# A change to a kernel

A Trainium2 kernel in Tile for eight cores. Each change is traced through the code before it is run; then its result is given, and at the end why.

## The inputs

From the reference program:

~~~python
kernel_name = 'mk_adj_resnorm_d2_adj_64_36567a'
def setup_float32(seed: int = 0):
    np.random.seed(seed)
    _w = jnp.asarray
    def _rec_inputs():
        import jax
        import jax.numpy as jnp
        _gk = jax.random.key(0)
        x = -0.0002928 + 1 * jax.random.normal(jax.random.fold_in(_gk, 1), (8, 2048, 64), jnp.float32)
        _w = (1.0 + jnp.arange(2048, dtype=jnp.float32)) ** -0.5
        _w = _w / _w.mean()
        _pij = jnp.clip(0.00390625 * _w[:, None] * _w[None, :], 0.0, 1.0)
        _a = jax.random.uniform(jax.random.fold_in(_gk, 2), (2048, 2048)) < _pij
        _a = jnp.logical_or(_a, jnp.swapaxes(_a, -1, -2))
        _a = jnp.logical_or(_a, jnp.eye(2048, dtype=bool))
        _af = _a.astype(jnp.float32)
        _af = _af / jnp.maximum(_af.sum(-1, keepdims=True), 1.0)
        adj = _af
        return x, adj
    x, adj = _rec_inputs()
    def _L0_gnn_setup():
        import jax, jax.numpy as jnp
        import numpy as np
        key = jax.random.key(0)
        ks = jax.random.split(key, 5)
        B, N, IN, OUT, K, D = (32, 2048, 64, 64, 3, 16)
        x = jax.random.normal(ks[0], (B, N, IN), dtype=jnp.float32)
        A = jax.random.uniform(ks[1], (N, N), dtype=jnp.float32)
        A = A / jnp.sum(A, axis=-1, keepdims=True)
        embedding = jax.random.normal(ks[2], (N, D), dtype=jnp.float32) * 0.3
        weight = jax.random.normal(ks[3], (D, K, IN, OUT), dtype=jnp.float32) * 0.1
        bias = jax.random.normal(ks[4], (D, OUT), dtype=jnp.float32) * 0.1
        return {'x': x, 'A': A, 'embedding': embedding, 'weight': weight, 'bias': bias}
    _L0_gnn_all = _L0_gnn_setup()
    _L0_gnn_in = {k: v for k, v in _L0_gnn_all.items() if k in ('embedding', 'weight', 'bias', )}
    del _L0_gnn_all
    def _L1_gnn_setup():
        import jax, jax.numpy as jnp
        import numpy as np
        CHEB_K = 3
        EMBED_DIM = 16
        DIM_IN = 64
        DIM_OUT = 64
        key = jax.random.key(0)
        k1, k2, k3, k4, k5 = jax.random.split(key, 5)
        B, N, C, D = (32, 2048, DIM_IN, EMBED_DIM)
        x = jax.random.normal(k1, (B, N, C), dtype=jnp.float32)
        node_embeddings = jax.random.normal(k2, (N, D), dtype=jnp.float32)
        lap = jax.random.normal(k3, (N, N), dtype=jnp.float32) / jnp.sqrt(jnp.float32(N))
        weights_pool = jax.random.normal(k4, (D, CHEB_K + 1, C, DIM_OUT), dtype=jnp.float32) * 0.05
        bias_pool = jax.random.normal(k5, (D, DIM_OUT), dtype=jnp.float32) * 0.05
        return {'x': x, 'node_embeddings': node_embeddings, 'lap': lap, 'weights_pool': weights_pool, 'bias_pool': bias_pool}
    _L1_gnn_all = _L1_gnn_setup()
    _L1_gnn_in = {k: v for k, v in _L1_gnn_all.items() if k in ('node_embeddings', 'weights_pool', 'bias_pool', )}
    del _L1_gnn_all
    return {
        "x": x,
        "adj": adj,
        "L0_gnn_embedding": _L0_gnn_in["embedding"],
        "L0_gnn_weight": _L0_gnn_in["weight"],
        "L0_gnn_bias": _L0_gnn_in["bias"],
        "L1_gnn_node_embeddings": _L1_gnn_in["node_embeddings"],
        "L1_gnn_weights_pool": _L1_gnn_in["weights_pool"],
        "L1_gnn_bias_pool": _L1_gnn_in["bias_pool"],
    }
def setup_inputs():
    return {k: jnp.asarray(v).astype(jnp.bfloat16) for k, v in setup_float32(0).items()}
~~~

## The kernel

This version passes the check below.

~~~python
from concourse import mybir
import concourse.bass as bass
from concourse.libnrt import PhysicalAddress, get_dma_mask_from_physical, logical_to_physical_core_id
from concourse.kernels.custom_comms.operand import DstId, remote_transfer
from concourse.masks import make_identity
BF = mybir.dt.bfloat16
F32 = mybir.dt.float32
ALU = mybir.AluOpType
AF = mybir.ActivationFunctionType
AX = mybir.AxisListType
GROUPS = [list(range(8))]
CHUNKS = [
    [(0, 32), (32, 32), (64, 32), (96, 32)],
    [(0, 32), (32, 32), (64, 16), (80, 16), (96, 16), (112, 16)],
]
ORDER = [
    "a0+2 A0 A1 B0 c0 B1 c1 a2+2 A2 n0 n1 B2 c2 m0 A3 m1 s0 n2 B3 c3 m2 k n3 w m3 s1 s2 s3",
    "a2+4 A2 m1 B2 c2 A3 B3 c3 n2 A4 m2 A5 n3 B4 c4 B5 c5 m3 n4 n5 m4 m5",
]
def input_shard_spec():
    return {}
class Kern:
    def __init__(self, tc, ins, outs, sb, ps):
        self.tc, self.nc, self.ins, self.out, self.sb, self.ps = tc, tc.nc, ins, outs[0], sb, ps
        self.flip = 0
    def evac(self, out, in_, scale=None, eng=None):
        nc = self.nc
        if eng is None:
            self.flip = (self.flip + 1) % 9
            eng = "s" if self.flip % 2 == 0 or self.flip == 1 else "v"
        if eng == "s":
            if scale is None:
                nc.scalar.copy(out, in_)
            else:
                nc.scalar.activation(out=out, in_=in_, func=AF.Copy, scale=scale)
        else:
            if scale is None:
                nc.vector.tensor_copy(out, in_)
            else:
                nc.vector.tensor_scalar(out=out, in0=in_, scalar1=scale, scalar2=None, op0=ALU.mult)
    def mm_bank(self):
        return self.ps.tile([128, 512], F32, name="mmb", tag="mm", bufs=4)
    def mm_bank_bf(self):
        return self.ps.tile([128, 1024], BF, name="mmt", tag="mm", bufs=4)
    def big_bank_bf(self):
        return self.ps.tile([128, 1024], BF, name="bigt", tag="big", bufs=4)
    def big_bank(self):
        return self.ps.tile([128, 512], F32, name="bigb", tag="big", bufs=4)
    def load(self):
        nc, sb, ins = self.nc, self.sb, self.ins
        t = lambda shape, name, dt=BF: sb.tile(shape, dt, name=name)
        self.e_all = t([128, 16, 16], "e_all")
        self.e_own = [t([128, 2, 16], "e_own0"), t([128, 2, 16], "e_own1")]
        self.bias = [t([128, 2, 64], "bias0"), t([128, 2, 64], "bias1")]
        self.a_sb = sb.tile([128, 2, 2048], BF, name="a_sb", tag="apt")
        self.x_all = sb.tile([128, 8192], BF, name="x_all", tag="xall")
        self.xo = sb.tile([128, 8, 2, 64], BF, name="xo")
        self.e_ownB = t([64, 2, 2, 16], "e_ownB")
        e0, e1 = ins["L0_gnn_embedding"], ins["L1_gnn_node_embeddings"]
        W0 = ins["L0_gnn_weight"].rearrange("d k i o -> d (k i) o")
        self.W1 = ins["L1_gnn_weights_pool"].rearrange("d k i o -> d (k i) o")
        xv = self.x_all[:].rearrange("p (b f) -> p b f", b=8)
        sync = nc.sync
        def x_part(b0, b1, eng):
            eng.dma_start(
                out=xv[:, b0:b1], in_=ins["x"][b0:b1].rearrange("b (j t) c -> j b (t c)", t=16)
            )
        def w0a(g):
            sync.dma_start(out=self.wr[32 * g : 32 * g + 16], in_=W0[:, 0:128, :])
        nc.scalar.dma_start(out=self.e_all[:], in_=e1.rearrange("(j t) d -> j t d", t=16))
        x_part(0, 1, nc.scalar)
        pid = nc.sync.partition_id()
        own = bass.ds(pid * 2, 2)
        A = ins["adj"].rearrange("(j t) m -> j t m", t=16)
        for q in range(2):
            sync.dma_start(out=self.a_sb[:, q : q + 1], in_=A[:, bass.ds(pid * 2 + q, 1), :])
        sync.dma_start(out=self.e_own[1][:], in_=e1.rearrange("(j t) d -> j t d", t=16)[:, own, :])
        sync.dma_start(out=self.e_own[0][:], in_=e0.rearrange("(j t) d -> j t d", t=16)[:, own, :])
        x_part(1, 2, sync)
        for g in range(2):
            w0a(g)
        x_part(2, 4, sync)
        x_part(4, 8, sync)
        for g in range(2, 4):
            w0a(g)
        for jp in range(2):
            sync.dma_start(
                out=self.e_ownB[:, jp], in_=e0.rearrange("(a j t) d -> a j t d", j=2, t=16)[:, jp, own, :]
            )
        sync.dma_start(
            out=self.xo[:], in_=ins["x"].rearrange("b (j t) c -> j b t c", t=16)[:, :, own, :]
        )
        for l, n in ((0, "L0_gnn_bias"), (1, "L1_gnn_bias_pool")):
            for g in range(4):
                sync.dma_start(
                    out=self.bias[l][32 * g : 32 * g + 16], in_=ins[n][:, :].unsqueeze(1).to_broadcast([16, 2, 64])
                )
        for g in range(4):
            for jp in range(2):
                r = 32 * g + 16 * jp
                sync.dma_start(out=self.wrB[r : r + 16, 64 * jp : 64 * jp + 64], in_=W0[:, 128:192, :])
    def load_W1A(self):
        for g in range(4):
            self.nc.sync.dma_start(out=self.wr[32 * g : 32 * g + 16], in_=self.W1[:, 0:128, :])
    def load_W1B(self):
        self.wrB1 = self.sb.tile([128, 128, 64], BF, name="wrB1", tag="wrB")
        for g in range(4):
            self.nc.sync.dma_start(out=self.wrB1[32 * g : 32 * g + 16], in_=self.W1[:, 128:256, :])
    def consts(self):
        nc, sb = self.nc, self.sb
        t = lambda shape, name, dt=BF: sb.tile(shape, dt, name=name)
        self.wr = t([128, 128, 64], "wr")
        wr = self.wr[:].rearrange("p k o -> p (k o)")
        nc.vector.memset(wr[:, :4096].bitcast(F32), 0.0)
        nc.vector.memset(wr[:, 0 : 64 * 65 : 65], 1.0)
        self.erep = [t([128, 2, 4, 32], "erep0"), t([128, 2, 4, 32], "erep1")]
        for l in (1, 0):
            nc.vector.memset(self.erep[l][:], 0.0)
            nc.vector.memset(self.erep[l][:, :, :, 16:17], 1.0)
        self.ident = t([128, 128], "ident")
        make_identity(nc, self.ident[:])
        nc.gpsimd.memset(wr[:, 4096:].bitcast(F32), 0.0)
        self.wrB = sb.tile([128, 128, 64], BF, name="wrB", tag="wrB")
        nc.gpsimd.memset(self.wrB[:].rearrange("p k o -> p (k o)").bitcast(F32), 0.0)
        self.xt = [t([128, 8, 2, 2, 64], "xt0"), t([128, 8, 2, 2, 64], "xt1")]
        self.cmat = t([128, 128], "cmat")
        nc.gpsimd.memset(self.cmat[:], 0.0)
        for q in range(2):
            nc.gpsimd.memset(self.cmat[64 * q : 64 * q + 64, 64 * q : 64 * q + 64], -1.0 / 64)
        nc.gpsimd.tensor_tensor(out=self.cmat[:], in0=self.cmat[:], in1=self.ident[:], op=ALU.add)
        nc.scalar.preload_act_table_set("natural_log_exp_and_others")
        self.eps = t([128, 1], "eps", F32)
        nc.vector.memset(self.eps[:], 1e-5)
        self.P = t([128, 2, 2048], "P")
        self.mx = t([128, 2, 5], "mx", F32)
        self.st = t([128, 2, 4], "smst", F32)
        nc.gpsimd.memset(self.mx[:, :, 4:5], 0.0)
        self.XA = [sb.tile([128, 128, 2, 8], BF, name="XA0", tag="XA"), None]
        self.XB = [sb.tile([128, 64, 2, 2, 8], BF, name="XB0", tag="XB"), None]
        nc.gpsimd.memset(self.XB[0][0:64, :, 1], 0.0)
        nc.gpsimd.memset(self.XB[0][64:128, :, 0], 0.0)
        self.WA = [sb.tile([128, 128, 2, 64], BF, name="WA0", tag="WA"), None]
        self.WB = [t([128, 64, 2, 64], "WB0"), t([128, 128, 2, 64], "WB1")]
        self.AT = t([128, 16, 2, 128], "AT")
        self.eT = [t([128, 2, 128], "eT0"), t([128, 2, 128], "eT1")]
        self.eTB = t([128, 2, 64], "eTB")
        self.eT_all = t([128, 2048], "eT_all")
    def embed_own(self, l):
        nc = self.nc
        rep = self.erep[l]
        p = self.big_bank_bf()
        for q in range(2):
            nc.tensor.transpose(
                p[:, 128 * q : 128 * q + 128], rep[:, q].rearrange("p g d -> p (g d)"), self.ident[:]
            )
        self.evac(self.eT[l][:].rearrange("p q j -> p (q j)"), p[:, 0:256], eng="s")
    def rep_own(self, l):
        self.nc.vector.tensor_copy(
            self.erep[l][:, :, :, 0:16], self.e_own[l][:].unsqueeze(2).to_broadcast([128, 2, 4, 16])
        )
    def rep_B0(self):
        self.erepB = self.sb.tile([64, 2, 4, 2, 16], BF, name="erepB")
        for q in range(2):
            self.nc.vector.tensor_copy(
                self.erepB[:, q], self.e_ownB[:, :, q].unsqueeze(1).to_broadcast([64, 4, 2, 16])
            )
    def embed_B0(self):
        nc, rep = self.nc, self.erepB
        p = self.mm_bank_bf()
        for q in range(2):
            nc.tensor.transpose(
                p[:, 64 * q : 64 * q + 64], rep[:, q].rearrange("a g j d -> a (g j d)"), self.ident[0:64, 0:64]
            )
        self.evac(self.eTB[:].rearrange("p q a -> p (q a)"), p[:, 0:128], eng="s")
    def embed_all(self):
        nc, sb = self.nc, self.sb
        rep = sb.tile([128, 16, 8, 16], BF, name="erepall", tag="t1all")
        nc.vector.tensor_copy(rep[:], self.e_all[:].unsqueeze(2).to_broadcast([128, 16, 8, 16]))
        for half in range(2):
            p = self.mm_bank_bf()
            for i in range(8):
                nc.tensor.transpose(
                    p[:, 128 * i : 128 * i + 128],
                    rep[:, 8 * half + i].rearrange("p g d -> p (g d)"),
                    self.ident[:],
                )
            self.evac(self.eT_all[:, 1024 * half : 1024 * half + 1024], p[:], eng="v")
    def adj_T(self, q, h, eng):
        p = self.mm_bank_bf()
        pv = p[:].rearrange("p (t j) -> p t j", t=8)
        for t in range(8):
            self.nc.tensor.transpose(pv[:, t], self.a_sb[:, q, 8 * h + t :: 16], self.ident[:])
        self.evac(self.AT[:, 8 * h : 8 * h + 8, q], pv, eng=eng)
    def scores(self, q, gs, bank):
        banks = []
        for g in gs:
            b = bank()
            self.nc.tensor.matmul(
                b[:],
                lhsT=self.eT[1][32 * g : 32 * g + 16, q, :],
                rhs=self.eT_all[32 * g : 32 * g + 16, 512 * g : 512 * g + 512],
                start=True, stop=True, tile_position=(32 * g, 0),
            )
            banks.append(b)
        return banks
    def softmax_max(self, q, gs, banks):
        for g, b in zip(gs, banks):
            self.nc.vector.reduce_max(out=self.mx[:, q, g : g + 1], in_=b[:], axis=AX.X)
    def softmax_shift(self, q):
        nc, st = self.nc, self.st
        nc.vector.reduce_max(out=st[:, q, 0:1], in_=self.mx[:, q], axis=AX.X)
        nc.vector.tensor_scalar(
            out=st[:, q, 0:1], in0=st[:, q, 0:1], scalar1=-1.0, scalar2=None, op0=ALU.mult
        )
        nc.scalar.activation(out=st[:, q, 1:2], in_=st[:, q, 0:1], func=AF.Exp)
    def softmax_exp(self, q, gs, banks):
        for g, b in zip(gs, banks):
            self.nc.scalar.activation(
                out=self.P[:, q, 512 * g : 512 * g + 512], in_=b[:], func=AF.Exp, bias=self.st[:, q, 0:1],
            )
    def softmax_step(self, q, step, kind, i, groups=4):
        gs = (0, 1) if step % 2 == 0 else (2, 3)
        e = "ssss" if step < 2 else "vvvv"
        if step == 2:
            self.softmax_shift(q)
        banks = self.scores(q, gs, self.big_bank)
        copies = self.unit(kind, i + step // 2, groups, e, (2, 3) if step % 2 == 0 else (0, 1))
        if step < 2:
            self.softmax_max(q, gs, banks)
        else:
            self.softmax_exp(q, gs, banks)
        for c in copies:
            c()
    def softmax_norm(self, q, eng):
        nc, st = self.nc, self.st
        nc.vector.tensor_scalar(
            out=self.P[:, q], in0=self.P[:, q], scalar1=st[:, q, 1:2], scalar2=None,
            op0=ALU.max, op1=ALU.add, accum_out=st[:, q, 2:3],
        )
        nc.vector.reciprocal(st[:, q, 3:4], st[:, q, 2:3])
        eng.tensor_scalar(
            out=self.P[:, q], in0=self.P[:, q], scalar1=st[:, q, 3:4], scalar2=None, op0=ALU.mult
        )
    def apt_T(self, q, h, eng):
        p = self.mm_bank_bf()
        pv = p[:].rearrange("p (t j) -> p t j", t=8)
        for t in range(8):
            m = 128 * (8 * h + t)
            self.nc.tensor.transpose(pv[:, t], self.P[:, q, m : m + 128], self.ident[:])
        return lambda: self.evac(self.PT[:, 8 * h : 8 * h + 8, q], pv, eng=eng)
    def wgen(self, l, raw, W, g, o, eng, rows=16):
        nc = self.nc
        b = self.big_bank()
        for k in range(2):
            nc.tensor.matmul(
                b[:, 256 * k : 256 * k + 256],
                lhsT=raw[32 * g : 32 * g + rows, :, o + k],
                rhs=self.eT[l][32 * g : 32 * g + rows].rearrange("p q j -> p (q j)"),
                start=True, stop=True, tile_position=(32 * g, 0),
            )
        return lambda: self.evac(
            W[:, :, :, o : o + 2].rearrange("p j q o -> p o q j"),
            b[:].rearrange("p (o q j) -> p o q j", o=2, q=2), eng=eng,
        )
    def wgen_B1(self, g, h, o, eng):
        nc = self.nc
        js = slice(64 * h, 64 * h + 64)
        b = self.big_bank()
        for k in range(4):
            nc.tensor.matmul(
                b[:, 128 * k : 128 * k + 128].rearrange("p (q j) -> p q j", q=2),
                lhsT=self.wrB1[32 * g : 32 * g + 16, :, o + k],
                rhs=self.eT[1][32 * g : 32 * g + 16, :, js],
                start=True, stop=True, tile_position=(32 * g, 0),
            )
        return lambda: self.evac(
            self.WB[1][:, js, :, o : o + 4].rearrange("p j q o -> p o q j"),
            b[:].rearrange("p (o q j) -> p o q j", o=4, q=2), eng=eng,
        )
    def wgen_B0(self, g, o, eng):
        nc = self.nc
        b = self.big_bank()
        for k in range(4):
            nc.tensor.matmul(
                b[:, 128 * k : 128 * k + 128],
                lhsT=self.wrB[32 * g : 32 * g + 32, :, o + k],
                rhs=self.eTB[32 * g : 32 * g + 32].rearrange("p q a -> p (q a)"),
                start=True, stop=True, tile_position=(32 * g, 0),
            )
        return lambda: self.evac(
            self.WB[0][:, :, :, o : o + 4].rearrange("p a q o -> p o q a"),
            b[:].rearrange("p (o q a) -> p o q a", o=4, q=2), eng=eng,
        )
    def unit(self, kind, i, groups=4, e="svsv", gs=range(4)):
        if kind == "A0":
            es = [self.wgen(0, self.wr, self.WA[0], g % groups, 8 * i + 2 * g, e[g], 17) for g in gs]
        elif kind == "B0":
            es = [self.wgen_B0(g, 16 * i + 4 * g, e[g]) for g in gs]
        elif kind == "B1":
            es = [self.wgen_B1(g, i // 4, 16 * (i % 4) + 4 * g, e[g]) for g in gs]
        else:
            es = [self.wgen(1, self.wr, self.WA[1], g, 8 * i + 2 * g, e[g], 17) for g in gs]
        return es
    def tick(self, n):
        self.count += n
        while self.plan and self.plan[0][0] <= self.count:
            self.plan.pop(0)[1]()
    def set_plan(self, fills, at, small):
        self.count = 0
        self.plan = sorted([*zip(at, fills, strict=True), *small], key=lambda p: p[0])
    def unit_now(self, *args):
        for copy_out in self.unit(*args):
            copy_out()
    def own_T(self, l, h):
        p = self.mm_bank_bf()
        pv = p[:].rearrange("p (q b j) -> p q b j", q=2, b=4)
        for q in range(2):
            for b in range(4):
                self.nc.tensor.transpose(
                    pv[:, q, b], self.xt[l][:, 4 * h + b, q].rearrange("p k c -> p (k c)"), self.ident[:]
                )
        for q in range(2):
            self.evac(
                self.XA[l][:, :, q, 4 * h : 4 * h + 4].rearrange("p j b -> p b j"), pv[:, q], eng="sv"[q]
            )
    def evac_T(self, dst, r0, bc, pv, js, eng="s"):
        for b2 in range(2):
            self.evac(
                dst[r0 : r0 + 64, js, :, 2 * bc + b2].rearrange("c j q -> c q j"),
                pv[64 * b2 : 64 * b2 + 64], eng=eng,
            )
    def evac_t2(self, l, bc, pv):
        for b2 in range(2):
            b = 2 * bc + b2
            src, x = pv[64 * b2 : 64 * b2 + 64], self.XA[l][0:64, :, :, b]
            if l == 1:
                pieces = [(self.XB[1][0:64, :, :, b].rearrange("c j q -> c q j"), src, x.rearrange("c j q -> c q j"))]
            else:
                pieces = [
                    (
                        self.XB[0][64 * jp : 64 * jp + 64, :, jp, :, b].rearrange("c a q -> c q a"),
                        src.rearrange("p q (a j) -> p j q a", j=2)[:, jp],
                        x.rearrange("c (a j) q -> c j q a", j=2)[:, jp],
                    )
                    for jp in range(2)
                ]
            for out, y, x0 in pieces:
                self.nc.vector.scalar_tensor_tensor(
                    out=out, in0=y, scalar=2.0, in1=x0, op0=ALU.mult, op1=ALU.subtract
                )
    def natural(self, l, rhs, parts):
        nc, tc, sb = self.nc, self.tc, self.sb
        t1 = sb.tile([128, 2, 2, 256], BF, name=f"t1own{l}", tag="t1own")
        every = sb.tile([128, 8, 2, 512], BF, name="t1all", tag="t1all")
        ps = {}
        with tc.collective(replica_groups=GROUPS, shared_outs=[every[:]], sems=2) as cc:
            for h, cols, qs in parts:
                if h not in ps:
                    ps[h] = [self.mm_bank(), self.mm_bank()]
                w = cols.stop - cols.start
                last = cols.stop == 256 and 1 in qs
                for t in range(16):
                    for q in qs:
                        nc.tensor.matmul(
                            ps[h][q][:, cols], lhsT=self.AT[:, t, q], rhs=rhs(h, cols, t),
                            start=t == 0, stop=t == 15,
                        )
                    if t == 15 and last:
                        for q in range(2):
                            self.evac(t1[:, h, q], ps[h][q][:, 0:256], eng="sv"[q])
                    self.tick(w * len(qs) / 256)
                if last:
                    self.send(cc, every[:, :, h], t1[:, h].rearrange("p q f -> p (q f)"), cc.sems[h])
                    nc.gpsimd.tensor_copy(
                        self.xt[l][:, 4 * h : 4 * h + 4, :, 1], t1[:, h].rearrange("p q (b c) -> p b q c", b=4)
                    )
        return every
    def send(self, cc, dst, src, sem):
        inc = cc.remote_dma_broadcast_einops(dst, src, remote_sem=sem, repeat="R p f -> S p R f")
        cc.wait_inc(sem, inc, acquire=[dst])
    def hop_T(self, lhs, right, done, parts=(slice(0, 128),)):
        nc = self.nc
        for js in parts:
            n = js.stop - js.start
            for bc in range(4):
                p = self.mm_bank()
                pv = p[:, 0 : 2 * n].rearrange("p (q j) -> p q j", q=2)
                for t in range(16):
                    nc.tensor.matmul(
                        pv, lhsT=lhs(bc, t), rhs=right[:, t, :, js], start=t == 0, stop=t == 15
                    )
                    if t == 15:
                        done(bc, pv, js)
                    self.tick(n / 128)
    def apply_bias(self, l, ks):
        nc = self.nc
        for k in ks:
            J, n = CHUNKS[l][k]
            self.y[k] = self.big_bank() if k > 1 else self.mm_bank()
            g = slice(32 * (k % 4), 32 * (k % 4) + 16)
            nc.tensor.matmul(
                self.y[k][:, : 16 * n].rearrange("p (j q n) -> p j q n", q=2, n=8),
                lhsT=self.bias[l][g].rearrange("p q o -> p (q o)"),
                rhs=self.eT[l][g, :, J : J + n]
                .rearrange("p q j -> p j q").unsqueeze(3).to_broadcast([16, n, 2, 8]),
                start=True, stop=False, tile_position=(32 * (k % 4), 0),
            )
    def apply_A(self, l, k):
        J, n = CHUNKS[l][k]
        for j in range(n):
            self.nc.tensor.matmul(
                self.y[k][:, 16 * j : 16 * j + 16],
                lhsT=self.WA[l][:, J + j].rearrange("p q o -> p (q o)"),
                rhs=self.XA[l][:, J + j].rearrange("p q b -> p (q b)"),
                start=False, stop=False,
            )
    def apply_B(self, l, k):
        b = self.y[k]
        J, n = CHUNKS[l][k]
        w = 32 if l == 0 else 16
        for j in range(16 * n // w):
            i = 16 * J // w + j
            self.nc.tensor.matmul(
                b[:, w * j : w * j + w],
                lhsT=self.WB[l][:, i].rearrange("p q o -> p (q o)"),
                rhs=self.XB[l][:, i].rearrange("p j q b -> p (j q b)" if l == 0 else "p q b -> p (q b)"),
                start=False, stop=w * (j + 1) == 16 * n,
            )
    def copy_y(self, l, k):
        n = CHUNKS[l][k][1]
        bv = self.y[k][:, : 16 * n].rearrange("p (j q b) -> p q b j", q=2, b=8)
        for q in range(2):
            self.evac(
                self.yT[k][64 * q : 64 * q + 64], bv[64 * q : 64 * q + 64, q], eng="v" if l and k in (1, 3, 5) else "s"
            )
    def begin(self, l):
        sb = self.sb
        self.yT = [
            sb.tile([128, 8, n], BF, name=f"yT{l}{k}", tag=f"yT{k}") for k, (_, n) in enumerate(CHUNKS[l])
        ]
        self.res = sb.tile([128, 6, 256], BF, name=f"res{l}", tag="res")
        self.y, self.part, self.incs, self.then = {}, {}, [0, 0], ()
    def enter(self, l):
        sb = self.sb
        if l == 0:
            every = sb.tile([128, 8, 4, 256], BF, name="xall", tag="xall")
        else:
            every = sb.tile([128, 8, 1024], BF, name="ost", tag="wrB")
        self.every = every
        self.cm = self.tc.collective(replica_groups=GROUPS, shared_outs=[every[:]], sems=6 if l else 2)
        self.cc = self.cm.__enter__()
    def steps(self, l, order, meanwhile=lambda: ()):
        for step in order.split():
            k = int(step[1:].split("+")[0] or 0)
            if step[0] == "a":
                self.apply_bias(l, range(k, k + int(step.split("+")[1])))
            elif step[0] == "A":
                self.apply_A(l, k)
            elif step[0] == "B":
                self.apply_B(l, k)
            elif step[0] == "c":
                self.copy_y(l, k)
            elif step[0] == "n":
                self.part[k] = self.norm_a(l, k)
            elif step[0] == "m":
                self.norm_b(self.part[k])
                self.norm_c(l, k, self.part[k], self.res, self.every, self.cc)
            elif step[0] == "s":
                self.send_x1(k, 1)
            elif step[0] == "k":
                self.keep_warm(2)
            else:
                self.then = meanwhile()
    def finish(self, l, meanwhile=lambda: ()):
        self.steps(l, ORDER[l], meanwhile)
        for f in self.then:
            f()
        if l == 0:
            for h in range(2):
                self.cc.wait_inc(
                    self.cc.sems[h], self.incs[h], acquire=[self.every[:, :, 2 * h : 2 * h + 2]]
                )
        else:
            self.gather(self.cc, self.every, self.res)
        self.cm.__exit__(None, None, None)
        return self.res, self.every
    def norm_a(self, l, k):
        nc, sb = self.nc, self.sb
        n = CHUNKS[l][k][1]
        a = n // 8
        sq = sb.tile([128, 4, 64], BF, name=f"sq{l}{k}", tag=f"sq{k}")
        ss = sb.tile([128, 2, a], F32, name=f"ss{l}{k}", tag=f"ss{l}{k}")
        p = self.big_bank() if l and k < 1 else self.mm_bank()
        for b in range(n // 16):
            for bc in range(4):
                yT = self.yT[k]
                nc.tensor.matmul(
                    p[32 * bc : 32 * bc + 32, 128 * b : 128 * b + 128],
                    lhsT=yT[:, 2 * bc + b] if n == 32 else yT[:, 2 * bc : 2 * bc + 2].rearrange("p b j -> p (b j)"),
                    rhs=self.cmat[:], start=b == 0, stop=b == n // 16 - 1, tile_position=(0, 32 * bc),
                )
        nc.scalar.activation(
            out=sq[:, 0:a], in_=p[:, 0 : 64 * a].rearrange("p (a c) -> p a c", c=64), func=AF.Square, scale=0.125
        )
        nc.vector.reduce_sum(out=ss[:, 0], in_=sq[:, 0:a], axis=AX.X)
        return p, ss[:]
    def norm_b(self, part):
        nc, ss = self.nc, part[1]
        nc.scalar.activation(out=ss[:, 1], in_=ss[:, 0], func=AF.Ln, bias=self.eps[:])
        nc.scalar.activation(out=ss[:, 1], in_=ss[:, 1], func=AF.Exp, scale=-0.5)
    def norm_c(self, l, k, part, res, every, cc):
        p, ss = part
        J, n = CHUNKS[l][k]
        y = p[:, 0 : 8 * n]
        if n == 16:
            out = res[:, k, 0:128].rearrange("p (q c) -> p q c", q=2)
            y = y.rearrange("p (q c) -> p q c", q=2)
            rstd = ss[:, 1].unsqueeze(2).to_broadcast([128, 2, 64])
        else:
            out = (
                res[:, k].rearrange("p (q b c) -> p b q c", q=2, b=2) if l == 0
                else res[:, k].rearrange("p (b q c) -> p b q c", b=2, q=2)
            )
            y = y.rearrange("p (b q c) -> p b q c", b=2, q=2)
            rstd = ss[:, 1].rearrange("p (b q) -> p b q", b=2).unsqueeze(3).to_broadcast([128, 2, 2, 64])
        self.nc.vector.tensor_tensor(out=out, in0=y, in1=rstd, op=ALU.mult)
        if l == 0:
            self.send_x1(k, 0)
    def send_x1(self, k, h):
        J, n = CHUNKS[0][k]
        for bc in (2 * h, 2 * h + 1):
            self.incs[h] += self.cc.remote_dma_broadcast_einops(
                self.every[J : J + n, :, bc], self.res[32 * bc : 32 * bc + n, k],
                remote_sem=self.cc.sems[h], repeat="R p f -> S p R f",
            )
    def gather(self, cc, every, res):
        nc, tc = self.nc, self.tc
        for arm in tc.SwitchCoreId([mybir.EngineType.Pool, mybir.EngineType.SP]):
            rank = arm.logical % 8
            phys = lambda r: logical_to_physical_core_id(
                arm.logical - rank + r, arm.node_id_4, trn_type="TRN2"
            )
            root = PhysicalAddress.from_phys(phys(0), node_id=arm.node_id_4)
            masks = [get_dma_mask_from_physical(phys(r), phys(0)) for r in range(8)]
            assert arm.pa.phys == phys(rank)
            engines = [1 << e for e in range(16) if masks[rank] >> e & 1]
            eighths = [sum(engines[i::8]) for i in range(8)]
            if rank == 0:
                cc.wait_entry_barrier(synchronizes=[every[:]])
            for k, (J, n) in enumerate(CHUNKS[1]):
                js = slice(J, J + n)
                rows = [
                    res[32 * bc : 32 * bc + 32, k, 128 * b : 128 * b + 128] if n == 32
                    else res[32 * bc + 16 * b : 32 * bc + 16 * b + 16, k, 0:128]
                    for bc in range(4) for b in range(2)
                ]
                cc.remote_dma_fused([
                    remote_transfer(
                        dst_ids=[DstId(rid=root.rid, pnc=root.pnc)], dma_engine_mask=eighths[b],
                        remote_sem=cc.sems[k].sem, src=rows[b],
                        dst=every[js, b, 128 * rank : 128 * rank + 128],
                    )
                    for b in range(8)
                ])
            for k, (J, n) in enumerate(CHUNKS[1]) if rank == 0 else ():
                js = slice(J, J + n)
                cc.wait_inc(cc.sems[k], sum(m.bit_count() for m in masks), acquire=[every[js]])
                nc.sync.dma_start(
                    out=self.out.rearrange("b (j t) c -> j b (t c)", t=16)[js], in_=every[js]
                )
    def run(self):
        nc, sb = self.nc, self.sb
        E = mybir.EngineType
        with self.tc.manual_schedule(engines={E.PE, E.Activation, E.DVE, E.Pool, E.SP}):
            self.consts()
            self.load()
            self.body()
    def body(self):
        nc, sb = self.nc, self.sb
        self.keep_warm(7)
        self.embed_all()
        for q in range(2):
            self.adj_T(q, 0, "s")
            if q:
                for l in range(2):
                    self.rep_own(l)
            self.adj_T(q, 1, "v")
        self.embed_own(0)
        self.embed_own(1)
        xv = self.x_all[:].rearrange("p (b t c) -> p b t c", b=8, t=16)
        def a0(i, groups=4, e="svsv"):
            return lambda: self.unit_now("A0", i, groups, e)
        def step(q, n, kind, i, groups=4):
            return lambda: self.softmax_step(q, n, kind, i, groups)
        self.set_plan(
            [a0(0, 2), a0(1, 2)] + [step(0, n, "A0", 2, 4 if n > 1 else 2) for n in range(4)]
            + [a0(4), a0(5), a0(6, 4, "ssvs"), lambda: (a0(7, 4, "ssvs")(), self.load_W1A())]
            + [lambda i=i: self.unit_now("B0", i, 4, ("ssvs", "svsv", "ssvs", "sssv")[i]) for i in range(4)]
            + [self.load_W1B],
            [11, 17, 25, 32, 42, 52, 61, 70, 79, 88, 97, 106, 115, 126, 126.5],
            [
                (34, lambda: nc.gpsimd.tensor_copy(self.xt[0][:, :, :, 0], self.xo[:])),
                (65, self.rep_B0), (67, lambda: self.own_T(0, 0)), (74, self.embed_B0),
                (84, lambda: self.own_T(0, 1)),
            ],
        )
        t1 = self.natural(
            0, lambda h, cols, t: xv[:, 4 * h + cols.start // 64 : 4 * h + cols.stop // 64, t, :],
            [(0, slice(0, 128), (q,)) for q in range(2)]
            + [(0, slice(128, 256), (0, 1)), (1, slice(0, 256), (0, 1))],
        )
        self.PT = sb.tile([128, 16, 2, 128], BF, name="PT", tag="apt")
        halves = lambda every: lambda bc, t: every[
            :, t // 2, bc // 2, 256 * (t % 2) + 128 * (bc % 2) : 256 * (t % 2) + 128 * (bc % 2) + 128
        ]
        self.hop_T(
            halves(t1), self.AT, lambda bc, pv, js: self.evac_t2(0, bc, pv),
        )
        self.softmax_norm(0, nc.vector)
        def warm():
            self.XA[1] = sb.tile([128, 128, 2, 8], BF, name="XA1", tag="XA")
            self.XB[1] = sb.tile([128, 128, 2, 8], BF, name="XB1", tag="XB")
            self.WA[1] = sb.tile([128, 128, 2, 64], BF, name="WA1", tag="WA")
            then = self.unit("A1", 0) + [self.apt_T(0, h, "sv"[h]) for h in range(2)]
            self.keep_warm(1)
            return then
        self.begin(0)
        self.enter(0)
        res, x1 = self.finish(0, warm)
        xn = sb.tile([128, 4, 2, 128], BF, name="xn")
        for k, (J, n) in enumerate(CHUNKS[0]):
            for bc in range(4):
                nc.sync.dma_start(
                    out=xn[J : J + n, bc].rearrange("p q f -> p (q f)"), in_=res[32 * bc : 32 * bc + n, k]
                )
        def own_x():
            for q in range(2):
                nc.gpsimd.tensor_copy(
                    self.xt[1][:, :, q, 0].rearrange("p (z b) c -> p z b c", b=2),
                    xn[:, :, q].rearrange("p z (b c) -> p z b c", b=2),
                )
        def u(i, e="svsv"):
            return lambda: self.unit_now("AB"[i // 8] + "1", i % 8, 4, e)
        u(1)()
        self.set_plan(
            [step(1, n, "A1", 2) for n in range(4)] + [u(4, "ssss")]
            + [u(i, "ssvs" if i in (5, 6, 8, 10, 11) else "svsv") for i in range(5, 16)],
            [10, 21, 32, 43, 54, 65, 76, 87, 98, 109, 120, 131, 142, 153, 164, 174],
            [
                (34, own_x), (48, lambda: self.softmax_norm(1, nc.vector)), (60, lambda: self.own_T(1, 0)),
                (82, lambda: self.own_T(1, 1)), (93, lambda: self.apt_T(1, 0, "v")()),
                (104, lambda: self.apt_T(1, 1, "v")()),
                (163, lambda: self.begin(1)), (167, lambda: self.steps(1, "a0+2 A0")),
                (171, lambda: self.steps(1, "B0 c0")), (176, lambda: (self.enter(1), self.steps(1, "A1"))),
                (181, lambda: self.steps(1, "n0 B1 c1")), (183, lambda: self.steps(1, "m0")),
                (190, lambda: self.steps(1, "n1")),
            ],
        )
        t1 = self.natural(
            1, lambda h, cols, t: x1[:, t // 2, 2 * h : 2 * h + 2, 128 * (t % 2) : 128 * (t % 2) + 128],
            [(h, slice(0, 256), (0, 1)) for h in range(2)],
        )
        self.hop_T(
            halves(t1), self.AT, lambda bc, pv, js: self.evac_t2(1, bc, pv),
        )
        self.hop_T(
            lambda bc, t: x1[:, t // 2, bc, 128 * (t % 2) : 128 * (t % 2) + 128],
            self.PT, lambda bc, pv, js: self.evac_T(self.XB[1], 64, bc, pv, js, eng="s"),
            (slice(0, 64), slice(64, 128)),
        )
        self.finish(1)
    def keep_warm(self, n):
        b = self.mm_bank()
        for _ in range(n):
            self.nc.tensor.matmul(
                b[:], lhsT=self.ident[:], rhs=self.ident[:].unsqueeze(1).to_broadcast([128, 4, 128]),
                start=True, stop=True,
            )
def kernel(tc, ins, outs):
    with tc.sbuf_pool(name="sb", bufs=1) as sb, tc.psum_pool(name="ps", bufs=1) as ps:
        Kern(tc, ins, outs, sb, ps).run()
~~~

## The check

Each version is built for the chip and then run in the instruction-level simulator with its race detector on. The run must end, and the outputs must be finite and agree with the reference within bounds. A version can fail by a data race, a semaphore race, a deadlock, NaN or inf, wrong values, a read of memory that it has not written, or a refusal by the build. The simulator fills memory that was never written with NaN and refuses most reads of bytes that still belong to an earlier tile. Tile gives a tile its slot at its first write; tiles of one tag take their slots in the order in which the code first writes them, while other ready work may be reordered; a deadlock over slots is found when the kernel is built. The race detector takes semaphore waits and drains, with what follows from them, as order. Queue order serves between TensorE's matmuls and transposes, except in the row-tile case below; on another engine it does not order a compute instruction's write after an earlier compute instruction's read, whatever the distance. It also counts as data races, when nothing orders them, two engines on one PSUM bank and 32-partition quadrant, reads included; two matmuls from different row tiles of one tiling mode into one bank and quadrant; and two Pool instructions in which different Q7 cores both read or both write the same 16 partitions, the cores being counted from each operand's start partition. A wait on an engine's compute instruction covers its earlier compute instructions. Most reads of SBUF or PSUM bytes last written under another tensor's name are refused, padding included.

## Change 1, to the kernel above

~~~diff
--- before.py
+++ after.py
@@ -301,6 +301,27 @@
         else:
             es = [self.wgen(1, self.wr, self.WA[1], g, 8 * i + 2 * g, e[g], 17) for g in gs]
         return es
+    def banks(self, first, e):
+        nc, copies = self.nc, []
+        for i, eng in enumerate(e):
+            b = self.big_bank() if i < 4 else self.mm_bank()
+            k = first + i
+            if k < 32:
+                n, o, js, raw, W, rows = 2, 2 * k, slice(0, 128), self.wr, self.WA[1], 17
+            else:
+                n, o, h, raw, W, rows = 4, 4 * (k % 16), (k - 32) // 16, self.wrB1, self.WB[1], 16
+                js = slice(64 * h, 64 * h + 64)
+            w = 512 // n
+            for j in range(n):
+                g = 32 * (i if i < 4 else (j + 2 * i) % 4)
+                nc.tensor.matmul(
+                    b[:, w * j : w * j + w].rearrange("p (q j) -> p q j", q=2),
+                    lhsT=raw[g : g + rows, :, o + j], rhs=self.eT[1][g : g + rows, :, js],
+                    start=True, stop=True, tile_position=(g, 0),
+                )
+            copies.append((W[:, js, :, o : o + n].rearrange("p j q o -> p o q j"), b, n, eng))
+        for dst, b, n, eng in copies:
+            self.evac(dst, b[:].rearrange("p (o q j) -> p o q j", o=n, q=2), eng=eng)
     def tick(self, n):
         self.count += n
         while self.plan and self.plan[0][0] <= self.count:
@@ -643,17 +664,19 @@
             return lambda: self.unit_now("AB"[i // 8] + "1", i % 8, 4, e)
         u(1)()
         self.set_plan(
-            [step(1, n, "A1", 2) for n in range(4)] + [u(4, "ssss")]
-            + [u(i, "ssvs" if i in (5, 6, 8, 10, 11) else "svsv") for i in range(5, 16)],
-            [10, 21, 32, 43, 54, 65, 76, 87, 98, 109, 120, 131, 142, 153, 164, 174],
+            [step(1, n, "A1", 2) for n in range(4)] + [u(4, "ssss"), u(5, "ssvs")]
+            + [lambda i=i, e=e: self.banks(24 + 6 * i, e) for i, e in enumerate(
+                ["svssvs", "svssvs", "svssvs", "svssvs", "svsvsv", "svsvsv", "svsv"]
+            )],
+            [10, 21, 32, 43, 54, 65, 76, 90, 104, 118, 131, 144, 157],
             [
                 (34, own_x), (48, lambda: self.softmax_norm(1, nc.vector)), (60, lambda: self.own_T(1, 0)),
-                (82, lambda: self.own_T(1, 1)), (93, lambda: self.apt_T(1, 0, "v")()),
-                (104, lambda: self.apt_T(1, 1, "v")()),
-                (163, lambda: self.begin(1)), (167, lambda: self.steps(1, "a0+2 A0")),
-                (171, lambda: self.steps(1, "B0 c0")), (176, lambda: (self.enter(1), self.steps(1, "A1"))),
-                (181, lambda: self.steps(1, "n0 B1 c1")), (183, lambda: self.steps(1, "m0")),
-                (190, lambda: self.steps(1, "n1")),
+                (82, lambda: self.own_T(1, 1)), (98, lambda: self.apt_T(1, 0, "v")()),
+                (114, lambda: self.apt_T(1, 1, "v")()),
+                (160.2, lambda: (self.begin(1), self.enter(1), self.steps(1, "a0+2 A0"))),
+                (165, lambda: self.steps(1, "B0 c0")), (170, lambda: self.steps(1, "A1")),
+                (175, lambda: self.steps(1, "n0 B1 c1")), (178, lambda: self.steps(1, "m0")),
+                (189, lambda: self.steps(1, "n1")),
             ],
         )
         t1 = self.natural(
~~~

### Trace

1. The hunks, in order.
- A new method `banks(first, e)` takes one PSUM tile per letter of `e`: tag `big` for i = 0..3, tag `mm` for i = 4, 5. It fills them by matmuls from `wr` or `wrB1` with `eT[1]`, then copies them to `WA[1]` or `WB[1]`.
- The layer-1 fill list drops `u(6)` to `u(15)` for seven `banks` calls starting at 24, 30, ..., 60. The times become 13 numbers.
- The small list moves both layer-1 `apt_T` calls and the early layer-1 steps. `self.enter(1)` moves from 176 to 160.2, beside `begin(1)`.

2. Does the new plan still fill every column? The fills are 4 steps, `u(4, "ssss")`, `u(5, "ssvs")` and 7 calls, 13 in all, so `strict=True` is met by 13 times. Units 0 to 5 of A1 cover o = 0..47 (unit 0 in `warm`, 1 by `u(1)()`, 2 and 3 by the steps). `banks(24)` begins at o = 2*24 = 48. k = 31 gives o = 62, which ends `WA[1]`. k = 32 gives h = 0, o = 0; k = 47 gives h = 0, o = 60; k = 48 gives h = 1, o = 0; k = 63 gives h = 1, o = 60. The letters number 6*6 + 4 = 40, equal to 64 - 24. No column is missing or doubled.

3. Do the shapes agree? For k < 32, n = 2 and w = 256, so the slice is viewed as q = 2, j = 128 against `eT[1][g : g + 17, :, 0:128]`. For k >= 32, w = 128, j = 64, `js` a half. The copies view the bank as (o q j) with o = n, matching the destination. `dst` is built before `js` changes. Row 16 of each group in `wr` comes from the memset under the same name, since `load_W1A` writes 16 rows only; `erep` sets its matching column to 1. These operands are written before use, and start partitions are 0, 32, 64 or 96.

4. Can the slots deadlock? Natural of layer 1 counts 2 per t, 32 t in all, so it ends at 64. The next hop counts 64, to 128, and the last hop another 64, to 192. All `banks` calls therefore fall at 90 or later, when one `mm` tile is held by `hop_T`. Two more make three of four. `y[0]` and `y[1]` take `mm` tiles only at 160.2, after the last call, `"svsv"`, which takes no `mm` tile. The `big` tiles of a call are all copied out in that call before the next call writes four more. No cycle shows.

5. Does an earlier `enter(1)` catch live bytes of `wrB1`, whose tag `ost` shares? The last reads are in `banks(60)` at 157. It is issued before the entry at 160.2, and the tile's release depends on those reads. The question closes on the times 157 and 160.2.

6. Do the moved steps read finished data? `"B0 c0"` at 165 takes j = 0..31 of `XB[1]`. The first half of the last hop, `slice(0, 64)`, runs from 128 to 160 and calls `done` before the tick that reaches 160. `WB[1]` is complete at 157. `A1` at 170 and `B1` at 175 use j = 32..63, also inside that half. `n0` follows `c0`, `m0` at 178 follows `n0`, and `n1` at 189 follows `c1`. The last tick is 192, so none is left behind. `apt_T` at 98 and 114 precedes the hop over `PT` starting at 128.

7. Which row tiles write each bank? The line is `g = 32 * (i if i < 4 else (j + 2 * i) % 4)`. First trip of `banks(24)`: i = 0 gives g = 0 for j = 0 and 1. i = 1, 2, 3 give 32, 64, 96, constant across j. One bank thus sees one row tile, as in `wgen`, where `32 * g` is fixed per bank.

8. The trip i = 4, k = 28 < 32, has n = 2. j = 0: (0 + 8) % 4 = 0, g = 0, columns 0..255. j = 1: (1 + 8) % 4 = 1, g = 32, columns 256..511. Both go to the same tile `b` from `self.mm_bank()`. i = 5, k = 29: (0 + 10) % 4 = 2 and 3, so g = 64 and 96 in one bank. A middle call, `banks(36)` with i = 4, k = 40, n = 4: g = 0, 32, 64, 96, four row tiles in one bank.

9. Is that bank one bank and all quadrants? `[128, 512]` F32 is 2048 bytes per partition, exactly one 2 KiB bank. lhsT has 128 columns, so each matmul writes partitions 0..127, all four quadrants. The row tiles differ: `tile_position=(g, 0)` with 17 or 16 rows sits in one 32-row strip at 0, 32, 64 or 96. It is the same tiling mode for both.

10. Could anything order the two matmuls? They are neighbours in the `for j` loop with only the next operand slices between, and no wait or copy falls between them; copies are appended and issued after the whole loop. Disjoint columns do not help: the Trainium skill's page "PSUM — Partial Sum Buffer" says different row tiles cannot access one bank at the same time, that software must synchronise them, and that two TensorE writes from different row tiles of one tiling mode into one bank and quadrant raise a collision. Matmuls on distinct row groups run concurrently by the Trainium skill's page "TensorE: Matmul & The Clock Gate", so queue order is not a separation. Tile gives two TensorE instructions queue order only and tells the author to give each row tile its own PSUM tile, which this line does not do.

11. Does `start=True` add a second fault? Each matmul clears the has_written bits of the bank over its quadrants, but no group there continues with `start=False`, so overwriting is right for every column. The values would be sound if the two writes were apart; this closes.

12. Are the remaining new accesses safe? The `"s"` and `"v"` copies read different banks, since each `b` is its own tile, and each waits on the matmuls of that tile. `apply_bias` writes one row tile per bank and is followed by full-height matmuls, a different tiling mode. `norm_a` uses column tiles on different quadrants.

13. Weighing: slots, coverage and ordering of the moved steps close. The rotation of g with j in the i >= 4 banks puts two or four row tiles into one PSUM bank and quadrant with nothing between. It happens in six of the seven calls, on every schedule, first at `banks(24, ...)` with i = 4. The build shows no reason to refuse it, so the forecast is that the simulator's race detector reports a PSUM bank conflict between the matmuls at g = 0 and g = 32.

Verdict before the run: it fails with a data race (chance of passing: 3 in 100).

### Result

The version failed with a data race.

~~~text
concourse.bass_interp.WorkerRaceCondition: Worker process crashed during simulation: 1 (exit code 1), 2 (exit code 1), 3 (exit code 1), 4 (exit code 1), 5 (exit code 1), 6 (exit code 1), 8 (exit code 1)
Worker 1 raised bass_rust.PsumBankConflict: PSUM bank conflict (core 0): PE WRITE(mmb_1350) and the earlier PE WRITE(mmb_1350) both use PSUM bank 0, partitions 0-31, and nothing orders them: the earlier instruction is PE instruction #1538 and engine PE is only synchronized with PE instructions through #1498. PSUM collision: two Tensor Engine matmuls from different row tiles (stationary operands at SBUF partitions 0 and 32, tiling mode 32x128) write the same PSUM bank quadrant (partitions 0-127 and 0-127) without ordering. The PE array runs different row tiles of one tiling mode concurrently; o [cut]
Prior Instruction I-1351 :  PE Matmult out=[dt.float32@mmb_1350_set:[[512, 128], [1, 256]]] in=[dt.bfloat16@eT1_142_set:[[256, 17], [1, 256]], dt.bfloat16@wr_102_set+56:[[8192, 17], [64, 128]]] start_tensor_calc=True stop_tensor_calc=True tile_size=(32, 128) tile_position=(0, 0) ldweights=False  layer=timed_kernel
Current Instruction I-1352 :  PE Matmult out=[dt.float32@mmb_1350_set+256:[[512, 128], [1, 256]]] in=[dt.bfloat16@eT1_142_set+8192:[[256, 17], [1, 256]], dt.bfloat16@wr_102_set+262201:[[8192, 17], [64, 128]]] start_tensor_calc=True stop_tensor_calc=True tile_size=(32, 128) tile_position=(32, 0) ldweights=False  update:S[PE_88]+=2 layer=timed_kernel
Prior Instruction Traceback:
File "kernel.py", line 704, in kernel
Kern(tc, ins, outs, sb, ps).run()
File "kernel.py", line 598, in run
self.body()
File "kernel.py", line 686, in body
self.hop_T(
File "kernel.py", line 415, in hop_T
self.t
~~~

## Trying a fix

Step 8 already found this fault: `mmb_1350` is its bank k = 28. The weight offsets +56 and +262201 (32 * 8192 + 57) are o = 56 and 57 at row tiles 0 and 32, in I-1351 and I-1352. Each bank needs one row tile for every j.

~~~diff
--- before.py
+++ after.py
@@ -314,5 +314,5 @@
             w = 512 // n
             for j in range(n):
-                g = 32 * (i if i < 4 else (j + 2 * i) % 4)
+                g = 32 * (i % 4)
                 nc.tensor.matmul(
                     b[:, w * j : w * j + w].rearrange("p (q j) -> p q j", q=2),
~~~

Now g depends on i alone, so banks 4 and 5 use only row tiles 0 and 32, for both weight sources. `wr`, `wrB1` and `eT[1]` hold the same rows in all four groups, so values stay. Tile counts and copies are unchanged: at most three of four `mm` slots at once. The remaining risk is a second fault in the moved steps or the earlier `enter(1)`, which the first race hid; their order traced sound. Chance of passing: 88 in 100.

The patched version passed the check.

The run confirms that one row tile per bank cures the fault. The bank conflict is gone, and the values, slots and moved steps pass the check; the patched version was not run on a chip. It adds no wait and keeps `banks`, its six-bank calls and the new plan. It gives up the rotation of `g` with `j`: a six-bank call now uses row tiles 0 and 32 for two banks each, and 64 and 96 for one each.

## Why change 1 failed

The deciding rule is on the Trainium skill's PSUM page: different row tiles of one tiling mode may not write one bank and quadrant at once, and software must keep them apart. Before the change, `wgen` and `wgen_B1` took `g` as an argument and so fixed it for a whole bank. The fault is real on the chip: the same page measured such writes as error 1004 at four or more columns per matmul, and these write 256 or 128.

The trace in hindsight. The forecast was right. Steps 8 to 10 decided it: step 8 computed the row groups of the bank, and step 10 gave the rule.

One step is false. Step 4 says that all `banks` calls fall at 90 or later, but the four steps, `u(4, "ssss")` and `u(5, "ssvs")` take the times 10 to 65, so the call for `banks(24, ...)` falls at 76. That is still inside the first hop, which runs from 64 to 128 and holds one `mm` tile, so the slot count of the step is unchanged. The counts of step 6 stand: 4 * 16 * 0.5 = 32 per half, and the last tick is 192.

The failing run had already started the simulator, so the build had found no deadlock over slots, as step 4 expected. It stopped at the bank conflict and left steps 5 and 6 untested. The patched version keeps `enter(1)` at 160.2 and the moved steps, and its pass bears out both.

To carry over. When a change spreads small-K matmuls over row groups, check for each PSUM bank and 32-partition quadrant that the matmuls of one tiling mode that write it with nothing ordering them but the queue have the same row in `tile_position`, even if their columns are disjoint.
